# A change to a kernel

A Trainium2 kernel in raw Bass. Each change is traced through the code before it is run; then its result is given, and at the end why.

## The inputs

The reference program's inputs, by name, type and shape:

~~~text
x: float32 [3125, 256]
src: int32 [50000]
dst: int32 [50000]
L0_gnn_W_self: float32 [256, 256]
L0_gnn_W_neigh: float32 [256, 256]
L0_mix_Wqkv: float32 [768, 256]
L0_mix_ln1_g: float32 [256]
L0_mix_ln1_b: float32 [256]
L0_mix_W1: float32 [256, 256]
L0_mix_b1: float32 [256]
L0_mix_W2: float32 [256, 256]
L0_mix_b2: float32 [256]
L0_mix_ln2_g: float32 [256]
L0_mix_ln2_b: float32 [256]
L0_ffn_router_w: float32 [32, 256]
L0_ffn_router_b: float32 [32]
L0_ffn_W1: float32 [32, 256, 64]
L0_ffn_b1: float32 [32, 64]
L0_ffn_W2: float32 [32, 64, 256]
L0_ffn_b2: float32 [32, 256]
L1_gnn_W: float32 [256, 256]
L1_gnn_b: float32 [256]
L1_mix_Wq: float32 [256, 256]
L1_mix_Wkv: float32 [512, 256]
L1_mix_Wproj: float32 [256, 256]
L1_mix_bproj: float32 [256]
L1_ffn_gate_w: float32 [256, 8]
L1_ffn_gate_b: float32 [8]
L1_ffn_w1: float32 [8, 256, 1024]
L1_ffn_b1: float32 [8, 1024]
L1_ffn_w2: float32 [8, 1024, 256]
L1_ffn_b2: float32 [8, 256]
~~~

## The kernel

This version passes the check below. Parts that the changes do not touch are left out, as marked.

~~~python
import numpy as np
import concourse.bass as bass
from concourse import mybir
from contextlib import ExitStack
F32 = mybir.dt.float32
I32 = mybir.dt.int32
U32 = mybir.dt.uint32
ALU = mybir.AluOpType
ACT = mybir.ActivationFunctionType
AX = mybir.AxisListType
P = 128
N = 3125
D = 256
KD = D // P
NT = -(-N // P)
TAIL = N - (NT - 1) * P
CT = 5
NC = NT // CT
CN = CT * P
NP = NT * P
E = 50000
GT = 8
GH = GT // 2
GE = GT * P
NG = -(-E // GE)
ET = NG * GT
R = 7
LAG = 1
PARTS = 7
KPARTS = 3
MAXN = NG * NT + 2
H = 8
# ... lines 33 to 48 left out
SENT = -3.0e38
FMAX = 3.4028234e38
AP_ = D + 1
class Chain:
    def __init__(self, eng, sem, idle):
        self.eng, self.sem, self.idle = eng, sem, idle
        self.base, self.k, self.i, self.per = 0, 0, None, 0
    def loop(self, i, per):
        self.base += self.k
        self.i, self.per, self.k = i, per, 0
    def end(self, trips):
        assert self.k == self.per, (self.k, self.per)
        self.base += self.per * trips
        self.i, self.k = None, 0
    def link(self, ins):
        ins.then_inc(self.sem, 1)
        self.k += 1
    def join(self):
        if self.i is None:
            self.eng.wait_ge(self.sem, self.base + self.k)
        else:
            self.eng.wait_ge(self.sem, self.i * self.per + (self.base + self.k))
            self.eng.sem_inc(self.idle, 1)
def build(nc, a, out):
    ctx = ExitStack()
    with ctx:
        def sb(n, s, d=F32):
            return ctx.enter_context(nc.sbuf_tensor(n, s, d))
        def dr(n, s, d=F32):
            return nc.dram_tensor(n, s, d, kind="Internal").ap()
        xnT_d = dr("xnT_d", [P, KD, NP])
        table = [dr("table0", [NP, D]), dr("table1", [NP, D])]
        slots = [dr("slots0", [NB0 * P, D]), dr("slots1", [XB1, D])]
        yslots = [dr("yslots0", [NB0 * P, D]), dr("yslots1", [E1 * CAP, D])]
        X = sb("X", [P, NT, D])
        acc = sb("acc", [P, (NT + 1) * AP_])
# ... lines 85 to 100 stand in the diff
        ones = sb("ones", [P, P])
        valid = sb("valid", [P, NT])
        eps = sb("eps", [P, 1])
        sm = sb("sm", [NG, 12])
        smi = sb("smi", [NG, 3], I32)
        lo0 = sb("lo0", [1, 1])
        oh = sb("oh", [P, GT, P])
        st = sb("st", [P, CT, 6])
        mv = sb("mv", [P, CT, 2])
        rs = sb("rs", [P, NT])
        nm = sb("nm", [P, NT])
# ... lines 112 to 115 left out
        wn = sb("wn", [P, KD, D])
        ws = sb("ws", [P, KD, D])
        wqkv = sb("wqkv", [P, KD, 3 * D])
        wm1 = sb("wm1", [P, KD, D])
        wm2 = sb("wm2", [P, KD, D])
        lng = sb("lng", [P, 5, D])
        lnc = sb("lnc", [P, KD, 2])
        b1c = sb("b1c", [P, KD])
# ... lines 124 to 134 stand in the diff
        KVb = sb("KVb", [P, 2, P + HH])
        KS = ws[:, :, 0:P]
        Mx = wm2
        den = sb("den", [P, CT * H])[:]
# ... lines 139 to 141 left out
        ps = ctx.enter_context(nc.psum_tensor("ps", [P, 8 * 512], F32))
        B = 512
        def bank(i, w=512, n=1):
# ... lines 145 to 153 left out
        ring4 = ring[:].rearrange("p (r j f) -> p r j f", r=R, f=AP_)
# ... lines 155 to 198 left out
        y0 = [flat3(Wk)[:, 0:Q0 * D], flat3(tmp)[:, 0:Q0 * D]]
        w11 = ring[:, 0:2 * KD * F1].rearrange("p (s k f) -> p s k f", s=2, k=KD)
        w21 = ring[:, 2 * KD * F1:4 * KD * F1].rearrange("p (s m f) -> p s m f", s=2, m=MT)
        h1 = acc[:, 0:MT * CAP].rearrange("p (m n) -> p m n", m=MT)
# ... lines 203 to 209 stand in the diff
        S = {}
        names = """early_in lists_in b_self_in_psum start_set loaded consts made pairs_prepared pairs_summed
            pairs_listed idle_p idle_a idle_v idle_t idle_s dve_chain act_chain landed oh_half half_used added
# ... lines 213 to 217 left out
            b_y_in_psum b_sum2_stats b_std2 b_scale2 b_normed2 b_den_in_psum b_q_scaled b_y_read x_out y_scaled
            deg_ready deg_sd r_rows_normed r_rows_transposed r_xT_written r_logits_in_psum r_logits_read
            r_rows_copied oh_ready ranks_in_psum blocks_named routed logits_exp_done logits_shifted zeroed
# ... lines 221 to 227 stand in the diff
        e_put = [ctx.enter_context(nc.semaphore(f"e_put{h}")) for h in range(2)]
# ... lines 229 to 241 stand in the diff
        def _(sp):
# ... lines 243 to 288 stand in the diff
                if L == 0:
                    sp.wait_ge(S["b_y_in_psum"], NC)
                    sp.dma_start(wn[:], a["wg1"]).then_inc(S["weights1_loaded"], 16)
                    sp.dma_start(wqkv[:], a["wqkv1"]).then_inc(S["weights1_loaded"], 16)
# ... lines 293 to 295 left out
                    def load(q, p):
                        for h in range(2):
                            sp.dma_start(xb0(p, h), slots[0][bass.ds(q * (TURN0 * P) + h * (Q0 * P), Q0 * P), :].rearrange("(s p) f -> p s f", p=P)).then_inc(e_in[p][h], 16)
# ... lines 299 to 349 left out
        def _(gp):
            gp.memset(X[:, NT - 1, :], 0.0).then_inc(S["start_set"], 1)
            gp.memset(eps[:], 1e-5).then_inc(S["start_set"], 1)
            gp.memset(dst[:], -1.0).then_inc(S["start_set"], 1)
            gp.memset(tri[:], 1.0).then_inc(S["consts"], 1)
            gp.memset(tris[:], 1.0).then_inc(S["consts"], 1)
            gp.memset(ident[:], 0.0).then_inc(S["consts"], 1)
            gp.memset(ones[:], 1.0).then_inc(S["consts"], 1)
            gp.wait_ge(S["consts"], 4)
            gp.affine_select(out=tri[:], in_=tri[:], compare_op=ALU.is_ge, fill=0.0, base=0, pattern=[[1, P]], channel_multiplier=-1).then_inc(S["made"], 1)
            gp.affine_select(out=tris[:], in_=tris[:], compare_op=ALU.is_gt, fill=0.0, base=0, pattern=[[1, P]], channel_multiplier=-1).then_inc(S["made"], 1)
# ... lines 361 to 370 stand in the diff
                else:
                    off = 2
                def freed(g):
                    n = gp.value_load(bi_row[0:1, g:g + 1], min_val=1, max_val=MAXN)
                    gp.wait_ge(S["half_used"], n * 2 + off)
                    gp.sem_inc(S["idle_p"], 1)
# ... lines 377 to 382 stand in the diff
                def arrived(g):
# ... lines 384 to 389 stand in the diff
                    if g >= LAG:
                        arrived(g - LAG)
                for g in range(NG - LAG, NG):
                    arrived(g)
                gp.wait_ge(S["routed"], L + 1)
                gp.wait_ge(S["r_rows_copied"], NC * (L + 1))
                gp.wait_ge(S["zeroed"], 16 * 2 * (NC - 1))
                for t in range(NT):
                    gp.indirect_dma_start(slots[L], bass.IndirectOffsetOnAxis(ap=sidx[:, t:t + 1], axis=0), XALL[:, t, :], None,
                                          bounds_check=slots[L].shape[0] - 1, oob_is_err=False).then_inc(S["scattered"], 16)
# ... lines 400 to 407 left out
        def _(ac):
# ... lines 409 to 416 left out
            def held(sem, val):
                ac.wait_ge(S[sem], val)
                ac.sem_inc(S["idle_a"], 1)
            def root(k, c):
                held("stat", c + (k * NC + 1))
                ac.activation(sd[:], mv[:, :, 1], ACT.Sqrt, bias=eps[:]).then_inc(S["stat_sd"], 1)
            def copyT(sem_in, sem_out, val, at=0):
                held(sem_in, val)
                ac.activation(xT[:].rearrange("p k n -> p (k n)"), ps[:, at:at + KD * CN], ACT.Copy).then_inc(S[sem_out], 1)
            for L in range(2):
                if L == 1:
                    ac.wait_ge(S["deg_ready"], 1)
                    ac.activation(dinv[:], deg[:], ACT.Sqrt, bias=ones[:, 0:1]).then_inc(S["deg_sd"], 1)
                def rows_in(c):
                    held("a_xT_stored", (c + NC * L + 1) * 16)
                    copyT("a_rows_transposed", "a_xT_written", v5(L, c), 2 * B)
                def normed_rows(c):
                    for j in range(CT):
# ... lines 435 to 478 stand in the diff
                    ac.wait_ge(S["mproj_in_psum"], 1)
                    ac.activation(Mx[:].rearrange("p a f -> p (a f)"), bank(1, 512), ACT.Copy).then_inc(S["mproj_written"], 1)
                with ac.Fori(0, NC) as c:
# ... lines 482 to 487 left out
                    ac.activation(ex[:], tmp[:], ACT.Exp, scale=-1.0).then_inc(S["b_exp_done"], 1)
                    if L == 0:
                        for j in range(CT):
                            i = ac.activation(XN[:, j, :], X[:, bass.ds(c * CT + j, 1), :].rearrange("p a f -> p (a f)"), ACT.Identity,
                                              scale=rs[:, bass.ds(c * CT + j, 1)], bias=nm[:, bass.ds(c * CT + j, 1)])
# ... lines 493 to 574 left out
        def _(v):
            ch = Chain(v, S["dve_chain"], S["idle_v"])
            def do(ins):
                ch.link(ins)
                ch.join()
            def held(sem, val):
                v.wait_ge(S[sem], val)
                v.sem_inc(S["idle_v"], 1)
            def flat(t):
                return t[:].rearrange("p j f -> p (j f)")
# ... lines 585 to 602 left out
            def whole_rows(L):
                for c in range(NC):
                    if L == 0:
                        v.wait_ge(x_in[c], 32 if c == NC - 1 else 16)
                    else:
                        v.wait_ge(back[c], 16 * CT)
                        do(v.tensor_tensor(rows(c), rows(c), ring[:, c * CT * D:(c + 1) * CT * D], ALU.add))
                    spread(c)
                    do(scales(2 * L, c))
                    if L == 1:
                        q = slice(c * CT, (c + 1) * CT)
                        v.tensor_tensor(rs2[:, q], rs[:, q], dinv[:, q], ALU.mult)
# ... lines 615 to 660 stand in the diff
                s1 = v.value_load(seg_row[0:1, bass.ds(at + k1, 1)], min_val=1, max_val=MAXN)
                reached[0] = s1
                with v.Fori(s0, s1) as n:
# ... lines 664 to 667 left out
                    for h in range(2):
                        v.wait_ge(S["half_used"], (n + n0) * 2 + (h + 1))
                        v.tensor_tensor(oh[:, GH * h:GH * (h + 1), :], iota[:, bass.ds(w128, P)].unsqueeze(1).to_broadcast([P, GH, P]),
                                        dst[:, bass.ds(g4 + GH * h, GH)].unsqueeze(2).to_broadcast([P, GH, P]), ALU.is_equal).then_inc(S["oh_half"], 1)
# ... lines 672 to 674 left out
            for L in range(2):
# ... lines 676 to 681 left out
                k_ps = ps[:, 0:CT * B].rearrange("p (j f) -> p j f", f=B)[:, :, 0:D]
                kv_ps = ps[:, 0:2 * B].rearrange("p (a f) -> p a f", a=2)[:, :, 0:P + 1]
                def heads():
                    ch.link(v.memset(KVb[:], 0.0))
                    if L == 1:
                        ch.link(v.memset(KS[:], 0.0))
                    ch.join()
                    for q in range(2):
                        for h in range(HH):
                            r = slice(HD * h, HD * (h + 1))
                            ch.link(v.tensor_copy(KVb[r, q, HD * h:HD * (h + 1)], KV[r, q, HD * h:HD * (h + 1)]))
                            if L == 0:
                                ch.link(v.tensor_copy(KVb[r, q, P + h:P + h + 1], KV[r, q, P:P + 1]))
                            else:
                                ch.link(v.tensor_copy(KS[r, q, HD * h:HD * (h + 1)], KV[r, q, P:P + 1].to_broadcast([HD, HD])))
                    ch.join()
                    v.sem_inc(S["kv_ready"], 1)
                def features(c, more):
                    for q in range(2):
                        ch.link(v.tensor_copy(Vb[:, :, q, P], valid[:, bass.ds(c * CT, CT)]))
                    held("a_values_written", v5(L, c))
# ... lines 703 to 736 stand in the diff
                v.memset(ps[:, 6 * B:8 * B], 0.0).then_inc(S["pairs_listed"], 1)
                v.wait_ge(S["pairs_listed"], -(-MAXN // 512) + 2 + L)
                if L == 1:
# ... lines 740 to 749 left out
                parts = (PARTS, PARTS - KPARTS)[L]
# ... lines 751 to 808 left out
                v.sem_inc(S["idle_v"], 1)
# ... lines 810 to 830 left out
                        v.sem_inc(S["agg_read"], 1)
# ... lines 832 to 921 left out
                            v.sem_inc(S["idle_v"], 1)
# ... lines 923 to 943 left out
        def _(pe):
            mm = nc.tensor.matmul
            tp = nc.tensor.transpose
            def held(sem, val):
                pe.wait_ge(S[sem], val)
                pe.sem_inc(S["idle_t"], 1)
            def transposes(srcb, sem, at=0):
                for j in range(CT):
                    for k in range(KD):
                        i = tp(ps[:, at + k * CN + j * P:at + k * CN + (j + 1) * P], srcb[:, j, k * P:(k + 1) * P], ident[:])
                i.then_inc(S[sem], 1)
            def keys_and_values():
                for j in range(CT):
                    for k in range(KD):
# ... lines 958 to 980 stand in the diff
                for m in range(KD):
                    for a0, a1 in pieces[m]:
                        for q in k(m):
# ... lines 984 to 986 left out
            def segment(L, at, n0, k0, k1):
# ... lines 988 to 990 left out
                with pe.Fori(s0, s1) as n:
                    pr = pe.value_load(pair_row[0:1, bass.ds(n, 1)], min_val=0, max_val=((NT + 1) << 19) - 1)
                    g = pe.snap(pr // (1 << 12) % 128, min_val=0, max_val=NG - 1)
                    pe.wait_ge(S["landed"], g + (NG * L + 1))
                    pe.sem_inc(S["idle_t"], 1)
                    for h in range(2):
                        pe.wait_ge(S["oh_half"], (n + n0) * 2 + (h + 1))
                        for j in range(GH * h, GH * (h + 1)):
                            i = mm(ps[:, bass.ds(((n + n0) % 2) * B + 6 * B, AP_)], oh[:, j, :],
                                   ring[:, bass.ds((g % R) * (GT * AP_) + j * AP_, AP_)], start=j == 0, stop=j == GT - 1)
                        i.then_inc(S["half_used"], 1)
# ... lines 1002 to 1031 stand in the diff
                        transposes(XN, "a_rows_transposed", 2 * B)
                        segment(L, c * KPARTS, n0, 0, 1)
                        held("a_xT_written", v5(L, c))
                        held("a_ktv_added", v5(L, c))
# ... lines 1036 to 1040 left out
                pe.wait_ge(S["a_ktv_added"], NC * (L + 1) + 1)
                if L == 0:
                    pe.wait_ge(S["a_messages_in_sbuf"], NC)
# ... lines 1044 to 1054 left out
                parts = (PARTS, PARTS - KPARTS)[L]
# ... lines 1056 to 1252 left out
~~~

## The check

Each version is built for the chip and then run in the instruction-level simulator with its race detector on. The run must end, and the outputs must be finite and agree with the reference within bounds. A version can fail by a data race, a semaphore race, a deadlock, NaN or inf, wrong values, a read of memory that it has not written, or a refusal by the build. The simulator fills memory that was never written with NaN and refuses most reads of bytes that still belong to an earlier tile.

## Change 1, to the kernel above

~~~diff
--- before.py
+++ after.py
@@ -85,16 +85,17 @@
         ring = sb("ring", [P, R * GT * AP_])
         iota = sb("iota", [P, IW], mybir.dt.int16)
         TE = sb("TE", [P, 2 * CT * D])
-        step = ring[0:NG, 2560:2560 + MAXN]
+        SLOT = GT * AP_
+        step = ring[0:NG, 3 * SLOT:3 * SLOT + MAXN]
         src = sb("src", [P, ET], I32)
         dst = sb("dst", [P, DW])
         pair_row = sb("pair_row", [1, MAXN], I32)
-        g_row = ring[0:1, 0:MAXN]
-        w_row = ring[0:1, MAXN:2 * MAXN + 1]
+        g_row = ring[0:1, 3 * SLOT + MAXN:3 * SLOT + 2 * MAXN]
+        w_row = ring[0:1, 3 * SLOT + 2 * MAXN:3 * SLOT + 3 * MAXN + 1]
         bi_row = sb("bi_row", [1, NG], I32)
         seg_row = sb("seg_row", [1, NC * PARTS + 1], I32)
-        dg = ring[0:NG, 4096:4096 + GE].bitcast(I32)
-        dn = ring[0:NG, 5120:5120 + GE].bitcast(I32)
+        dg = ring[0:NG, SLOT:SLOT + GE].bitcast(I32)
+        dn = ring[0:NG, SLOT + GE:SLOT + 2 * GE].bitcast(I32)
         tri = sb("tri", [P, P])
         tris = sb("tris", [P, P])
         ident = sb("ident", [P, P])
@@ -124,11 +125,13 @@
         brow = sb("brow", [P, 2, D])
         XN = sb("XN", [P, CT, D])
         xT = sb("xT", [P, KD, CN])
+        xTs = [xT[:]] + [ring[:, k * SLOT:k * SLOT + KD * CN].rearrange("p (k n) -> p k n", k=KD) for k in (5, 6)]
         Kb = sb("Kb", [P, CT, D])
         Vb = sb("Vb", [P, CT, 2, P + 1])
         tmp = TE[:, 0:CT * D].rearrange("p (j f) -> p j f", f=D)
         ex = TE[:, CT * D:].rearrange("p (j f) -> p j f", f=D)
         Hs = sb("Hs", [P, CT, D])
+        Hs2 = [Hs[:], ring[:, 0:CT * D].rearrange("p (j f) -> p j f", f=D)]
         Wk = sb("Wk", [P, CT, D])
         m8 = sb("m8", [P, CT, 8])
         KV = sb("KV", [P, 2, P + 1])
@@ -203,7 +206,7 @@
         xb1 = [XN[:, 0:ST, :], Kb[:, 0:ST, :]]
         xb1T = xT[:, :, 0:ST * P]
         y1 = Wk[:, 0:ST, :]
-        warm = sb("warm", [P, 4])
+        warm = sb("warm", [P, 5])
         b11 = sb("b11", [P, E1 * MT])
         b21 = lng[0:1, 0:2, :]
         rt = sb("rt", [P, 8, NT])
@@ -221,7 +224,8 @@
             scattered e_rows_transposed e_xT_written e_hidden_in_psum e_hidden_written e_y_in_psum e_y_written
             f_rows_transposed f_xT_written f_hidden_in_psum f_hidden_written f_y_in_psum f_y_written f_y_stored
             out_stored weights1_loaded rows_scaled
-            agg_transposed aggT_written agg_in_psum agg_read""".split()
+            agg_transposed aggT_written agg_in_psum agg_read wn_in dst_ready valid_placed ring_ones
+            x_scales_ready a_k_in_psum a_k_read a_kv_cleared""".split()
         for n in names:
             S[n] = ctx.enter_context(nc.semaphore(n))
         e_in = [[ctx.enter_context(nc.semaphore(f"e_in{p}{h}")) for h in range(2)] for p in range(2)]
@@ -229,13 +233,18 @@
         f_in = [ctx.enter_context(nc.semaphore(f"f_in{s}")) for s in range(2)]
         x_in = [ctx.enter_context(nc.semaphore(f"x_in{c}")) for c in range(NC)]
         back = [ctx.enter_context(nc.semaphore(f"back{c}")) for c in range(NC)]
+        table_put = [ctx.enter_context(nc.semaphore(f"table_put{h}")) for h in range(2)]
         slot_in = [ctx.enter_context(nc.semaphore(f"slot_in{i}")) for i in range(R)]
+        R2 = 3 * B
+        MSG = 5 * B + D
+        G_AT = (0, 2 * B, 7 * B)
+        W_AT = (B, 6 * B, 7 * B + D)
         block = ctx.enter_context(nc.Block())
         def v5(L, c):
             return c + (NC * L + 1)
         first = [(oh[:].rearrange("p j n -> p (j n)")[:, 0:ET].bitcast(I32), a["dstT"]), (dg, a["dgrp"]), (dn, a["dnext"])]
         early = [(wqkv[:], a["wqkv0"])]
-        loads = [(wn[:], a["wn"]), (valid[:], a["valid"]), (brow[:], a["b1rows"]), (lnc[:], a["lnc"]), (src[:], a["srcT"]),
+        loads = [(valid[:], a["valid"]), (brow[:], a["b1rows"]), (lnc[:], a["lnc"]), (src[:], a["srcT"]),
                  (ws[:], a["ws"]), (wm1[:], a["wm1"]), (wm2[:], a["wm2"]), (lng[:], a["lng"]), (b1c[:], a["b1c"]), (rw[:], a["rw"]), (gw[:], a["gw"]),
                  (rrow[:], a["rrow"]), (b11[:], a["b11"])]
         @block.sync
@@ -243,46 +252,66 @@
             def held(sem, val):
                 sp.wait_ge(S[sem], val)
                 sp.sem_inc(S["idle_s"], 1)
-            for d, s in first:
-                sp.dma_start(d, s).then_inc(S["lists_in"], 16)
-            sp.wait_ge(S["start_set"], 1)
             for c in range(NC):
                 last = c == NC - 1
                 n = CT - 1 if last else CT
-                if c == 1:
-                    for d, s in early:
-                        sp.dma_start(d, s).then_inc(S["early_in"], 16)
+                if last:
+                    sp.wait_ge(S["start_set"], 1)
                 sp.dma_start(X[:, c * CT:c * CT + n, :], a["x"][c * CN:c * CN + n * P, :].rearrange("(j p) f -> p j f", p=P)).then_inc(x_in[c], 16)
+                if c == 0:
+                    sp.dma_start(wn[:], a["wn"]).then_inc(S["wn_in"], 16)
             sp.dma_start(X[0:TAIL, NT - 1, :], a["x"][(NT - 1) * P:N, :]).then_inc(x_in[NC - 1], 16)
+            for d, s in early:
+                sp.dma_start(d, s).then_inc(S["early_in"], 16)
+            for d, s in first:
+                sp.dma_start(d, s).then_inc(S["lists_in"], 16)
             for d, s in loads:
                 sp.dma_start(d, s).then_inc(S["loaded"], 16)
             sp.wait_ge(S["consts"], 6)
             for L in range(2):
-                def put(c, clear, last):
-                    held("a_xT_written", v5(L, c))
+                def put(c, last):
+                    held("a_xT_written", v5(1, c))
                     sp.dma_start(xnT_d[:, :, bass.ds(c * CN, CN)], xT[:]).then_inc(S["a_xT_stored"], 16)
-                    if clear:
-                        for z in slots:
-                            z = z.rearrange("(p r) f -> p (r f)", p=P)
-                            w = z.shape[1] // (NC - 1)
-                            sp.dma_start(z[:, bass.ds(c * w, w)], acc[:, 0:w]).then_inc(S["zeroed"], 16)
                     if last:
-                        sp.wait_ge(S["a_xT_stored"], 16 * NC * (L + 1) + 16)
-                        if L == 0:
-                            sp.wait_ge(S["a_messages_in_psum"], NC)
-                        else:
-                            sp.wait_ge(S["a_kv_in_psum"], 2 * NC)
+                        sp.wait_ge(S["a_xT_stored"], 16 * NC * 2 + 16)
+                        sp.wait_ge(S["a_kv_in_psum"], 2 * NC)
                         sp.dma_start(xT[:], xnT_d[:, :, 0:CN]).then_inc(S["b_xT_loaded"], 16)
-                    if L == 0:
-                        held("a_messages_final", v5(L, c))
-                        sp.dma_start(table[0][bass.ds(c * CN, CN), :].rearrange("(j p) f -> p j f", p=P), Hs[:]).then_inc(S["a_table_stored"], 16)
-                if L == 1:
+                def keep(c):
+                    sp.wait_ge(S["a_xT_written"], c + 1)
+                    sp.dma_start(xnT_d[:, :, c * CN:(c + 1) * CN], xTs[c % 3]).then_inc(S["a_xT_stored"], 16)
+                def offer(c):
+                    sp.wait_ge(S["a_messages_final"], c + 1)
+                    sp.dma_start(table[0][c * CN:(c + 1) * CN, :].rearrange("(j p) f -> p j f", p=P), Hs2[c % 2]).then_inc(table_put[c % 2], 16)
+                def clear(c):
+                    for z in slots:
+                        z = z.rearrange("(p r) f -> p (r f)", p=P)
+                        w = z.shape[1] // (NC - 1)
+                        sp.dma_start(z[:, c * w:(c + 1) * w], acc[:, 0:w]).then_inc(S["zeroed"], 16)
+                if L == 0:
+                    keep(0)
+                    clear(0)
+                    keep(1)
+                    clear(1)
+                    offer(0)
+                    clear(2)
+                    keep(2)
+                    keep(3)
+                    offer(1)
+                    clear(3)
+                    keep(4)
+                    offer(2)
+                    offer(3)
+                    offer(4)
+                    sp.wait_ge(S["a_xT_stored"], 16 * NC + 16)
+                    sp.wait_ge(S["a_kv_in_psum"], NC - 1)
+                    sp.dma_start(xT[:], xnT_d[:, :, 0:CN]).then_inc(S["b_xT_loaded"], 16)
+                else:
                     for c in range(NC):
                         sp.wait_ge(S["rows_scaled"], c + 1)
                         sp.dma_start(table[1][c * CN:(c + 1) * CN, :].rearrange("(j p) f -> p j f", p=P), a3[:, c * CT:(c + 1) * CT, 0:D]).then_inc(S["a_table_stored"], 16)
-                with sp.Fori(0, NC - 1) as c:
-                    put(c, L == 0, False)
-                put(NC - 1, False, True)
+                    with sp.Fori(0, NC - 1) as c:
+                        put(c, False)
+                    put(NC - 1, True)
                 with sp.Fori(1, NC) as c:
                     held(*(("b_self_in_psum", c + 1), ("b_q_in_psum", c + NC))[L])
                     sp.dma_start(xT[:], xnT_d[:, :, bass.ds(c * CN, CN)]).then_inc(S["b_xT_loaded"], 16)
@@ -361,10 +390,22 @@
             gp.affine_select(out=ident[:], in_=ident[:], compare_op=ALU.not_equal, fill=1.0, base=0, pattern=[[-1, P]], channel_multiplier=1).then_inc(S["made"], 1)
             gp.iota(iota[:], pattern=[[1, IW]], base=0, channel_multiplier=0, allow_small_or_imprecise_dtypes=True).then_inc(S["consts"], 1)
             gp.memset(acc[:], 0.0).then_inc(S["consts"], 1)
+            gp.wait_ge(S["lists_in"], 16 * len(first))
+            gp.wait_ge(S["start_set"], 3)
+            gp.tensor_copy(dst[:, 0:ET], oh[:].rearrange("p j n -> p (j n)")[:, 0:ET].bitcast(I32)).then_inc(S["dst_ready"], 1)
             gp.wait_ge(S["loaded"], 16 * len(loads))
-            gp.wait_ge(S["pairs_listed"], -(-MAXN // 512) + 1)
+            for q in range(2):
+                gp.tensor_copy(Vb[:, :, q, P], valid[:, 0:CT]).then_inc(S["valid_placed"], 1)
+            for c in range(NC - 2):
+                gp.wait_ge(S["a_k_read"], c + 1)
+                gp.wait_ge(S["a_exp_done"], c + 1)
+                gp.tensor_tensor(Kb[:], Kb[:], ex[:], ALU.add).then_inc(S["a_keys_written"], 1)
             for L in range(2):
-                gp.wait_ge(S["a_table_stored"], 16 * NC * (L + 1) + 16)
+                if L == 0:
+                    gp.wait_ge(table_put[0], 48)
+                    gp.wait_ge(table_put[1], 32)
+                else:
+                    gp.wait_ge(S["a_table_stored"], 16 * NC + 16)
                 if L == 1:
                     ntot = gp.value_load(bi_row[0:1, NG - 1:NG], min_val=1, max_val=MAXN)
                     off = gp.snap(ntot * 2 + 2)
@@ -377,6 +418,15 @@
                 def fetch(g):
                     if g >= R:
                         freed(g - R)
+                    elif L == 0:
+                        if g == 1:
+                            gp.wait_ge(S["pairs_prepared"], 1)
+                        if g == 3:
+                            gp.wait_ge(S["pairs_listed"], -(-MAXN // 512) + 1)
+                        if g == 5:
+                            gp.wait_ge(S["a_kv_in_psum"], NC)
+                            gp.wait_ge(S["a_xT_stored"], 16 * NC + 16)
+                        gp.memset(ring4[:, g, :, D:AP_], 1.0).then_inc(S["ring_ones"], 1)
                     for j in range(GT):
                         t = g * GT + j
                         gp.indirect_dma_start(ring4[:, g % R, j, 0:D], None, table[L], bass.IndirectOffsetOnAxis(ap=src[:, t:t + 1], axis=0)).then_inc(slot_in[g % R], 16)
@@ -384,6 +434,8 @@
                     b = g % R
                     before = L * (NG // R + (1 if b < NG % R else 0))
                     gp.wait_ge(slot_in[b], (g // R + 1 + before) * (16 * GT))
+                    if L == 0 and g < R:
+                        gp.wait_ge(S["ring_ones"], g + 1)
                     gp.sem_inc(S["landed"], 1)
                 for g in range(NG):
                     fetch(g)
@@ -435,44 +487,98 @@
                         i = ac.activation(XN[:, j, :], X[:, bass.ds(c * CT + j, 1), :].rearrange("p a f -> p (a f)"), ACT.Identity,
                                           scale=rs[:, bass.ds(c * CT + j, 1)], bias=nm[:, bass.ds(c * CT + j, 1)])
                     i.then_inc(S["a_rows_normed"], 1)
-                for c in range(NC):
-                    root(2 * L, c)
-                    if L == 0 and c == 1:
-                        rows_in(0)
-                    if L == 1:
+                def normed_rows(c):
+                    for j in range(CT):
+                        i = ac.activation(XN[:, j, :], X[:, bass.ds(c * CT + j, 1), :].rearrange("p a f -> p (a f)"), ACT.Identity,
+                                          scale=rs[:, bass.ds(c * CT + j, 1)], bias=nm[:, bass.ds(c * CT + j, 1)])
+                    i.then_inc(S["a_rows_normed"], 1)
+                if L == 0:
+                    def rows_ready(c):
+                        ac.wait_ge(S["x_scales_ready"], c)
+                        ac.wait_ge(S["a_rows_transposed"], c)
+                        normed_rows(c)
+                    def x_turned(c):
+                        if c >= 3:
+                            ac.wait_ge(S["a_xT_stored"], 16 * (c + 1))
+                            ac.wait_ge(S["a_kv_in_psum"], c - 2)
+                        ac.wait_ge(S["a_rows_transposed"], c + 1)
+                        ac.activation(xTs[c % 3], ps[:, 0:KD * CN].rearrange("p (k n) -> p k n", k=KD), ACT.Copy).then_inc(S["a_xT_written"], 1)
+                    def message_out(c):
+                        if c >= 2:
+                            ac.wait_ge(table_put[c % 2], 16 * (c // 2))
+                        ac.wait_ge(S["a_messages_in_psum"], c + 1)
+                        ac.activation(Hs2[c % 2], ps[:, MSG:MSG + CT * D].rearrange("p (j f) -> p j f", f=D), ACT.Copy).then_inc(S["a_messages_in_sbuf"], 1)
+                    k0 = ps[:, R2:R2 + CT * D].rearrange("p (j f) -> p j f", f=D)
+                    def key_out(c):
+                        ac.wait_ge(S["a_k_in_psum"], c + 1)
+                        ch.link(ac.activation(tmp[:], k0, ACT.Relu, scale=-1.0))
+                        ac.activation(Kb[:], k0, ACT.Relu).then_inc(S["a_k_read"], 1)
+                        ch.join()
+                        ac.activation(ex[:], tmp[:], ACT.Exp, scale=-1.0).then_inc(S["a_exp_done"], 1)
+                    def value_out(c):
+                        ac.wait_ge(S["a_kv_in_psum"], c + 1)
+                        for j in range(CT):
+                            i = ac.activation(Vb[:, j, :, 0:P], k0[:, j, :].rearrange("p (a f) -> p a f", a=2), ACT.Copy, scale=valid[:, c * CT + j:c * CT + j + 1])
+                        i.then_inc(S["a_values_written"], 1)
+                    ac.activation(warm[:, 4:5], eps[:], ACT.Sqrt)
+                    root(0, 0)
+                    root(0, 1)
+                    x_turned(0)
+                    for c in range(2, NC):
+                        root(0, c)
+                    ac.activation(warm[:, 0:1], eps[:], ACT.Exp)
+                    message_out(0)
+                    rows_ready(1)
+                    x_turned(1)
+                    rows_ready(2)
+                    message_out(1)
+                    ac.wait_ge(S["loaded"], 16 * len(loads))
+                    key_out(0)
+                    x_turned(2)
+                    rows_ready(3)
+                    value_out(0)
+                    message_out(2)
+                    x_turned(3)
+                    rows_ready(4)
+                    key_out(1)
+                    message_out(3)
+                    value_out(1)
+                    x_turned(4)
+                    key_out(2)
+                    message_out(4)
+                    value_out(2)
+                    for c in range(3, NC):
+                        key_out(c)
+                        value_out(c)
+                else:
+                    for c in range(NC):
+                        root(2, c)
                         ac.wait_ge(S["stat_rs"], NC + c + 1)
                         for t in range(c * CT, (c + 1) * CT):
                             i = ac.activation(a3[:, t, 0:D], X[:, t, :], ACT.Identity, scale=rs2[:, t:t + 1], bias=nm2[:, t:t + 1])
                         i.then_inc(S["rows_scaled"], 1)
-                if L == 0:
-                    ac.wait_ge(S["consts"], 6)
-                    ac.wait_ge(S["loaded"], 16 * len(loads))
-                ac.wait_ge(S["made"], 3)
-                def products_out(c):
-                    held("a_kv_in_psum", v5(L, c))
-                    k_ps = ps[:, 0:CT * B].rearrange("p (j f) -> p j f", f=B)
-                    ch.link(ac.activation(tmp[:], k_ps[:, :, 0:D], ACT.Relu, scale=-1.0))
-                    ch.join()
-                    ac.activation(ex[:], tmp[:], ACT.Exp, scale=-1.0).then_inc(S["a_exp_done"], 1)
-                    for j in range(CT):
-                        i = ac.activation(Vb[:, j, :, 0:P], k_ps[:, j, D:2 * D].rearrange("p (a f) -> p a f", a=2), ACT.Copy, scale=valid[:, bass.ds(c * CT + j, 1)])
-                    i.then_inc(S["a_values_written"], 1)
-                    if L == 0:
-                        held("a_table_stored", v5(L, c) * 16)
-                        held("a_messages_in_psum", v5(L, c))
-                        ac.activation(Hs[:].rearrange("p j f -> p (j f)"), ps[:, 5 * B:5 * B + CT * D], ACT.Copy).then_inc(S["a_messages_in_sbuf"], 1)
-                ac.activation(warm[:, 2 * L:2 * L + 1], eps[:], ACT.Exp)
-                if L == 1:
+                    def rows_in(c):
+                        held("a_xT_stored", (c + NC + 1) * 16)
+                        copyT("a_rows_transposed", "a_xT_written", v5(1, c), 2 * B)
+                    def products_out(c):
+                        held("a_kv_in_psum", v5(1, c))
+                        k_ps = ps[:, 0:CT * B].rearrange("p (j f) -> p j f", f=B)
+                        ch.link(ac.activation(tmp[:], k_ps[:, :, 0:D], ACT.Relu, scale=-1.0))
+                        ch.join()
+                        ac.activation(ex[:], tmp[:], ACT.Exp, scale=-1.0).then_inc(S["a_exp_done"], 1)
+                        for j in range(CT):
+                            i = ac.activation(Vb[:, j, :, 0:P], k_ps[:, j, D:2 * D].rearrange("p (a f) -> p a f", a=2), ACT.Copy, scale=valid[:, bass.ds(c * CT + j, 1)])
+                        i.then_inc(S["a_values_written"], 1)
+                    ac.activation(warm[:, 2:3], eps[:], ACT.Exp)
                     normed_rows(0)
                     rows_in(0)
-                with ac.Fori(0, NC - 1) as c:
-                    ch.loop(c, 1)
-                    if L == 1:
+                    with ac.Fori(0, NC - 1) as c:
+                        ch.loop(c, 1)
                         normed_rows(c + 1)
-                    products_out(c)
-                    rows_in(c + 1)
-                ch.end(NC - 1)
-                products_out(NC - 1)
+                        products_out(c)
+                        rows_in(c + 1)
+                    ch.end(NC - 1)
+                    products_out(NC - 1)
                 if L == 1:
                     ac.wait_ge(S["context_in_psum"], 1)
                     ac.activation(CTx, bank(0, D).rearrange("p (a f) -> p a f", a=2), ACT.Copy).then_inc(S["context_in_sbuf"], 1)
@@ -615,46 +721,49 @@
                         v.tensor_tensor(nm2[:, q], nm[:, q], dinv[:, q], ALU.mult).then_inc(S["stat_rs"], 1)
                     elif c == 0:
                         normed(0, "a_rows_normed")
-            v.wait_ge(S["start_set"], 3)
-            v.wait_ge(S["lists_in"], 16 * len(first))
+                    else:
+                        v.sem_inc(S["x_scales_ready"], 1)
+            v.wait_ge(S["start_set"], 2)
+            whole_rows(0)
+            v.memset(KV[:], 0.0).then_inc(S["a_kv_cleared"], 1)
             lo, hi, ln, cnt, delta, bi = (sm[:, i:i + 1] for i in range(6))
-            do(v.tensor_copy(dst[:, 0:ET], oh[:].rearrange("p j n -> p (j n)")[:, 0:ET].bitcast(I32)))
-            ch.link(v.tensor_reduce(smi[:, 0:1], dg, AX.X, ALU.min))
-            ch.link(v.tensor_reduce(smi[:, 1:2], dg, AX.X, ALU.max))
-            do(v.tensor_reduce(smi[:, 2:3], dn, AX.X, ALU.min))
-            do(v.tensor_scalar(smi[:], smi[:], 7, None, ALU.arith_shift_right))
-            do(v.tensor_copy(sm[:, 0:3], smi[:]))
-            ch.link(v.tensor_copy(lo0[:], sm[0:1, 0:1]))
-            ch.link(v.scalar_tensor_tensor(cnt, hi, 1.0, lo, ALU.add, ALU.subtract))
-            do(v.scalar_tensor_tensor(delta, ln, -1.0, hi, ALU.add, ALU.subtract))
-            v.sem_inc(S["pairs_prepared"], 1)
-            whole_rows(0)
-            v.wait_ge(S["consts"], 6)
-            v.wait_ge(S["pairs_summed"], 1)
-            do(v.tensor_copy(bi, ps[0:NG, 6 * B:6 * B + 1]))
-            do(v.tensor_copy(bi_row[:], ps[0:1, 6 * B + 4:6 * B + 4 + NG]))
-            ch.link(v.memset(seg_row[:, 0:1], 0))
-            parts = NC * PARTS
-            ch.link(v.tensor_copy(seg_row[:, 1:parts], bi_row[:, 0:parts - 1]))
-            ch.link(v.tensor_copy(seg_row[:, parts:parts + 1], bi_row[:, NG - 1:NG]))
-            ch.link(v.memset(w_row[:, 0:1], NT))
-            do(v.tensor_scalar(step, iota[0:NG, 0:MAXN], bi, None, ALU.is_ge))
-            v.sem_inc(S["pairs_prepared"], 1)
-            for k, q in enumerate(range(0, MAXN, 512)):
-                m = min(512, MAXN - q)
-                v.wait_ge(S["pairs_summed"], 2 + k)
-                ch.link(v.tensor_scalar(g_row[0:1, q:q + m], ps[0:1, 6 * B:6 * B + m], float(NG - 1), None, ALU.min))
-                do(v.scalar_tensor_tensor(w_row[0:1, 1 + q:1 + q + m], ps[0:1, 7 * B:7 * B + m], lo0[0:1, 0:1], iota[0:1, q:q + m], ALU.add, ALU.add))
+            def borders():
+                v.wait_ge(S["lists_in"], 16 * len(first))
+                ch.link(v.tensor_reduce(smi[:, 0:1], dg, AX.X, ALU.min))
+                ch.link(v.tensor_reduce(smi[:, 1:2], dg, AX.X, ALU.max))
+                do(v.tensor_reduce(smi[:, 2:3], dn, AX.X, ALU.min))
+                do(v.tensor_scalar(smi[:], smi[:], 7, None, ALU.arith_shift_right))
+                do(v.tensor_copy(sm[:, 0:3], smi[:]))
+                ch.link(v.tensor_copy(lo0[:], sm[0:1, 0:1]))
+                ch.link(v.scalar_tensor_tensor(cnt, hi, 1.0, lo, ALU.add, ALU.subtract))
+                do(v.scalar_tensor_tensor(delta, ln, -1.0, hi, ALU.add, ALU.subtract))
+                v.sem_inc(S["pairs_prepared"], 1)
+            def steps():
+                v.wait_ge(S["pairs_summed"], 1)
+                do(v.tensor_copy(bi, ps[0:NG, 7 * B + D:7 * B + D + 1]))
+                do(v.tensor_copy(bi_row[:], ps[0:1, 7 * B + D + 4:7 * B + D + 4 + NG]))
+                ch.link(v.memset(seg_row[:, 0:1], 0))
+                parts = NC * PARTS
+                ch.link(v.tensor_copy(seg_row[:, 1:parts], bi_row[:, 0:parts - 1]))
+                ch.link(v.tensor_copy(seg_row[:, parts:parts + 1], bi_row[:, NG - 1:NG]))
+                ch.link(v.memset(w_row[:, 0:1], NT))
+                do(v.tensor_scalar(step, iota[0:NG, 0:MAXN], bi, None, ALU.is_ge))
+                v.sem_inc(S["pairs_prepared"], 1)
+            def columns():
+                for k, q in enumerate(range(0, MAXN, 512)):
+                    m = min(512, MAXN - q)
+                    v.wait_ge(S["pairs_summed"], 2 + k)
+                    ch.link(v.tensor_scalar(g_row[0:1, q:q + m], ps[0:1, G_AT[k]:G_AT[k] + m], float(NG - 1), None, ALU.min))
+                    do(v.scalar_tensor_tensor(w_row[0:1, 1 + q:1 + q + m], ps[0:1, W_AT[k]:W_AT[k] + m], lo0[0:1, 0:1], iota[0:1, q:q + m], ALU.add, ALU.add))
+                    v.sem_inc(S["pairs_listed"], 1)
+            def words():
+                do(v.scalar_tensor_tensor(g_row, g_row, float(1 << 5), w_row[:, 1:MAXN + 1], ALU.mult, ALU.add))
+                do(v.tensor_scalar(g_row, g_row, float(1 << 7), None, ALU.mult))
+                do(v.scalar_tensor_tensor(pair_row[:], w_row[:, 0:MAXN], float(1 << 19), g_row, ALU.mult, ALU.add))
                 v.sem_inc(S["pairs_listed"], 1)
-            ch.link(v.memset(KV[:], 0.0))
-            do(v.scalar_tensor_tensor(g_row, g_row, float(1 << 5), w_row[:, 1:MAXN + 1], ALU.mult, ALU.add))
-            do(v.tensor_scalar(g_row, g_row, float(1 << 7), None, ALU.mult))
-            do(v.scalar_tensor_tensor(pair_row[:], w_row[:, 0:MAXN], float(1 << 19), g_row, ALU.mult, ALU.add))
-            do(v.memset(ring4[:, :, :, D:AP_], 1.0))
-            v.sem_inc(S["pairs_listed"], 1)
-            v.wait_ge(S["loaded"], 16 * len(loads))
-            ch.link(v.tensor_tensor(brow[:, 0, :], brow[:, 0, :], brow[:, 1, :], ALU.add))
-            do(v.tensor_tensor(lng[:, 1, :], lng[:, 1, :], lng[:, 4, :], ALU.add))
+                v.wait_ge(S["loaded"], 16 * len(loads))
+                ch.link(v.tensor_tensor(brow[:, 0, :], brow[:, 0, :], brow[:, 1, :], ALU.add))
+                do(v.tensor_tensor(lng[:, 1, :], lng[:, 1, :], lng[:, 4, :], ALU.add))
             reached = [None]
             def segment(L, at, n0, k0, k1):
                 s0 = v.value_load(seg_row[0:1, bass.ds(at, 1)], min_val=0, max_val=MAXN) if k0 == 0 else reached[0]
@@ -703,34 +812,55 @@
                     v.scalar_tensor_tensor(Kb[:], k_ps, 0.0, ex[:], ALU.max, ALU.add).then_inc(S["a_keys_written"], 1)
                     if L == 0 and more:
                         normed(c + 1, "a_rows_normed")
-                def messages(c, more):
-                    features(c, more)
-                    held("a_messages_in_sbuf", c + 1)
+                def keys_values(c):
+                    held("a_ktv_in_psum", v5(1, c))
+                    v.tensor_tensor(KV[:], KV[:], kv_ps, ALU.add).then_inc(S["a_ktv_added"], 1)
+                    v.wait_ge(S["a_ktv_added"], v5(1, c) + 1)
+                    v.sem_inc(S["idle_v"], 1)
+                kv0_ps = ps[:, R2:R2 + 2 * D].rearrange("p (a f) -> p a f", a=2)[:, :, 0:P + 1]
+                def outer_added(c):
+                    v.wait_ge(S["a_ktv_in_psum"], c + 1)
+                    v.tensor_tensor(KV[:], KV[:], kv0_ps, ALU.add).then_inc(S["a_ktv_added"], 1)
+                def keys_final(c):
+                    v.wait_ge(S["a_k_read"], c + 1)
+                    v.wait_ge(S["a_exp_done"], c + 1)
+                    v.tensor_tensor(Kb[:], Kb[:], ex[:], ALU.add).then_inc(S["a_keys_written"], 1)
+                def best(c, between):
+                    H = Hs2[c % 2]
+                    v.wait_ge(S["a_messages_in_sbuf"], c + 1)
                     for r in range(4):
                         for j in range(CT):
-                            i = v.max(m8[:, j, :], (Hs if r == 0 else Wk)[:, j, :])
+                            i = v.max(m8[:, j, :], (H if r == 0 else Wk)[:, j, :])
                         do(i)
                         for j in range(CT):
-                            i = v.match_replace(Wk[:, j, :], m8[:, j, :], (Hs if r == 0 else Wk)[:, j, :], SENT)
+                            i = v.match_replace(Wk[:, j, :], m8[:, j, :], (H if r == 0 else Wk)[:, j, :], SENT)
                         do(i)
-                        if r == 0:
-                            keys_values(c)
-                    do(v.tensor_tensor(flat(Wk), flat(Wk), flat(Hs), ALU.not_equal))
-                    v.tensor_tensor(flat(Hs), flat(Wk), flat(Hs), ALU.mult).then_inc(S["a_messages_final"], 1)
-                    if not more:
-                        heads()
-                def keys_values(c):
-                    held("a_ktv_in_psum", v5(L, c))
-                    v.tensor_tensor(KV[:], KV[:], kv_ps, ALU.add).then_inc(S["a_ktv_added"], 1)
-                    v.wait_ge(S["a_ktv_added"], v5(L, c) + 1)
-                    v.sem_inc(S["idle_v"], 1)
+                        if r in between:
+                            outer_added(between[r])
+                    v.scalar_tensor_tensor(H, Wk[:], SENT, H, ALU.is_equal, ALU.mult).then_inc(S["a_messages_final"], 1)
                 n0 = 0
                 if L == 0:
-                    with v.Fori(0, NC - 1) as c:
-                        ch.loop(c, 11)
-                        messages(c, True)
-                    ch.end(NC - 1)
-                    messages(NC - 1, False)
+                    v.wait_ge(S["a_kv_cleared"], 1)
+                    best(0, {})
+                    best(1, {3: 0})
+                    best(2, {})
+                    best(3, {1: 1})
+                    best(4, {2: 2})
+                    borders()
+                    keys_final(3)
+                    steps()
+                    columns()
+                    outer_added(3)
+                    v.wait_ge(S["a_ktv_added"], NC)
+                    for q in range(2):
+                        ch.link(v.tensor_copy(Vb[:, :, q, P], valid[:, (NC - 1) * CT:NC * CT]))
+                    ch.join()
+                    keys_final(4)
+                    words()
+                    outer_added(4)
+                    v.wait_ge(S["a_ktv_added"], NC + 1)
+                    heads()
+                    v.wait_ge(S["dst_ready"], 1)
                     v.wait_ge(S["zeroed"], 16 * 2 * (NC - 1))
                 else:
                     n0 = v.snap(v.value_load(bi_row[0:1, NG - 1:NG], min_val=NG, max_val=MAXN))
@@ -958,23 +1088,79 @@
                         i = mm(ps[:, j * B:(j + 1) * B], xT[:, k, j * P:(j + 1) * P], wqkv[:, k, D:3 * D], start=k == 0, stop=k == KD - 1)
                 i.then_inc(S["a_kv_in_psum"], 1)
             pe.wait_ge(S["made"], 3)
+            cnt, delta = sm[:, 3:4], sm[:, 4:5]
+            def turned_rows(c):
+                pe.wait_ge(S["a_rows_normed"], c + 1)
+                pe.wait_ge(S["a_xT_written"], c)
+                transposes(XN, "a_rows_transposed")
+            def message(c, apart=None):
+                pe.wait_ge(S["a_xT_written"], c + 1)
+                pe.wait_ge(S["a_messages_in_sbuf"], c)
+                for j in (1, 2, 3, 4, 0):
+                    if j == 0 and apart is not None:
+                        pe.wait_ge(S[apart[0]], apart[1])
+                    for k in range(KD):
+                        i = mm(ps[:, MSG + j * D:MSG + (j + 1) * D], xTs[c % 3][:, k, j * P:(j + 1) * P], wn[:, k, :], start=k == 0, stop=k == KD - 1)
+                i.then_inc(S["a_messages_in_psum"], 1)
+            def half_product(c, at, read, sem):
+                for j in range(CT):
+                    if j == CT - 1:
+                        pe.wait_ge(S["a_messages_in_sbuf"], read)
+                    for k in range(KD):
+                        i = mm(ps[:, R2 + j * D:R2 + (j + 1) * D], xTs[c % 3][:, k, j * P:(j + 1) * P], wqkv[:, k, at:at + D], start=k == 0, stop=k == KD - 1)
+                i.then_inc(S[sem], 1)
+            def keys(c, read):
+                pe.wait_ge(S["a_ktv_added"], c + 1)
+                half_product(c, D, read, "a_k_in_psum")
+            def values(c, read):
+                pe.wait_ge(S["a_k_read"], c + 1)
+                half_product(c, 2 * D, read, "a_kv_in_psum")
+            def outer(c):
+                pe.wait_ge(S["a_values_written"], c + 1)
+                pe.wait_ge(S["a_keys_written"], c + 1)
+                for q in range(2):
+                    for j in range(CT):
+                        i = mm(ps[:, R2 + q * D:R2 + q * D + P + 1], Kb[:, j, q * P:(q + 1) * P], Vb[:, j, q, :], start=j == 0, stop=j == CT - 1)
+                i.then_inc(S["a_ktv_in_psum"], 1)
+            turned_rows(0)
+            pe.wait_ge(S["wn_in"], 16)
+            message(0)
+            turned_rows(1)
+            message(1)
+            pe.wait_ge(S["early_in"], 16 * len(early))
+            keys(0, 2)
+            turned_rows(2)
+            values(0, 2)
+            message(2, ("a_values_written", 1))
+            pe.wait_ge(S["valid_placed"], 2)
+            outer(0)
+            turned_rows(3)
+            keys(1, 3)
+            message(3, ("a_k_read", 2))
+            values(1, 4)
+            turned_rows(4)
+            outer(1)
+            keys(2, 4)
+            message(4, ("a_k_read", 3))
+            values(2, NC)
+            outer(2)
+            keys(3, NC)
+            values(3, NC)
             pe.wait_ge(S["pairs_prepared"], 1)
-            cnt, delta = sm[:, 3:4], sm[:, 4:5]
-            mm(ps[0:NG, 6 * B:6 * B + 1], tri[0:NG, 0:NG], cnt, start=True, stop=True)
-            mm(ps[0:1, 6 * B + 4:6 * B + 4 + NG], cnt, tri[0:NG, 0:NG], start=True, stop=True).then_inc(S["pairs_summed"], 1)
-            pe.wait_ge(S["a_rows_normed"], 1)
-            transposes(XN, "a_rows_transposed", 2 * B)
-            pe.wait_ge(S["early_in"], 16 * len(early))
-            pe.wait_ge(S["a_xT_written"], 1)
-            keys_and_values()
+            mm(ps[0:NG, 7 * B + D:7 * B + D + 1], tri[0:NG, 0:NG], cnt, start=True, stop=True)
+            mm(ps[0:1, 7 * B + D + 4:7 * B + D + 4 + NG], cnt, tri[0:NG, 0:NG], start=True, stop=True).then_inc(S["pairs_summed"], 1)
+            pe.wait_ge(S["a_xT_written"], NC)
+            pe.wait_ge(S["a_messages_in_sbuf"], NC)
             pe.wait_ge(S["pairs_prepared"], 2)
             for k, q in enumerate(range(0, MAXN, 512)):
                 m = min(512, MAXN - q)
-                if k:
-                    pe.wait_ge(S["pairs_listed"], k)
-                mm(ps[0:1, 6 * B:6 * B + m], ones[0:NG, 0:1], step[:, q:q + m], start=True, stop=True)
-                mm(ps[0:1, 7 * B:7 * B + m], delta, step[:, q:q + m], start=True, stop=True).then_inc(S["pairs_summed"], 1)
-            pe.wait_ge(S["pairs_listed"], -(-MAXN // 512))
+                mm(ps[0:1, G_AT[k]:G_AT[k] + m], ones[0:NG, 0:1], step[:, q:q + m], start=True, stop=True)
+                mm(ps[0:1, W_AT[k]:W_AT[k] + m], delta, step[:, q:q + m], start=True, stop=True).then_inc(S["pairs_summed"], 1)
+            outer(3)
+            keys(4, NC)
+            values(4, NC)
+            outer(4)
+            pe.wait_ge(S["pairs_listed"], -(-MAXN // 512) + 1)
             pe.wait_ge(S["loaded"], 16 * len(loads))
             pieces = [(0, B), (B, CN)], [(0, 2 * B - CN), (2 * B - CN, CN)]
             def across(stationary, moving, k):
@@ -1002,30 +1188,13 @@
             for L in range(2):
                 if L == 1:
                     pe.wait_ge(S["weights1_loaded"], 48)
-                def chunk(c, more):
-                    for j in range(CT):
-                        for k in range(KD):
-                            i = mm(ps[:, 5 * B + j * D:5 * B + (j + 1) * D], xT[:, k, j * P:(j + 1) * P], wn[:, k, :], start=k == 0, stop=k == KD - 1)
-                    i.then_inc(S["a_messages_in_psum"], 1)
-                    held("a_keys_written", v5(L, c))
-                    keys_times_values()
-                    if more:
-                        held("a_rows_normed", v5(L, c) + 1)
-                        transposes(XN, "a_rows_transposed", 2 * B)
-                        held("a_xT_written", v5(L, c) + 1)
-                        held("a_ktv_added", v5(L, c) + 1)
-                        keys_and_values()
                 def keys_times_values():
                     for q in range(2):
                         for j in range(CT):
                             i = mm(ps[:, q * B:q * B + P + 1], Kb[:, j, q * P:(q + 1) * P], Vb[:, j, q, :], start=j == 0, stop=j == CT - 1)
                     i.then_inc(S["a_ktv_in_psum"], 1)
                 n0 = 0
-                if L == 0:
-                    with pe.Fori(0, NC - 1) as c:
-                        chunk(c, True)
-                    chunk(NC - 1, False)
-                else:
+                if L == 1:
                     n0 = pe.snap(pe.value_load(bi_row[0:1, NG - 1:NG], min_val=NG, max_val=MAXN))
                     with pe.Fori(0, NC) as c:
                         held("a_rows_normed", v5(L, c))
~~~

### Trace

1. The hunks, in order.
- Scratch: `step`, `g_row`, `w_row`, `dg`, `dn` move inside `ring`. `xTs` adds ring slots 5 and 6, `Hs2` adds slot 0. `warm` grows to 5 columns.
- New semaphores, `table_put[2]`, and PSUM offsets `R2`, `MSG`, `G_AT`, `W_AT`.
- SP: x first, `wn` apart, `first` later, L=0 unrolled into `keep`, `offer`, `clear`.
- Pool: converts `dst`, places `valid`, adds three key chunks, writes ring ones per slot.
- ACT: L=0 unrolled, with a new Sqrt into `warm[:, 4:5]`.
- DVE: `best`, list building and `KV` sums are split.
- PE: L=0 unrolled with half products.

2. Ring ranges. `SLOT` = 8*257 = 2056. `dg` is 2056..3080 and `dn` 3080..4104, inside slot 1 (ends 4112). `step` is 6168..7395, `g_row` 7395..8622, `w_row` 8622..9850, inside slots 3 and 4 (end 10280). `xTs[1]` is 10280..11560, `xTs[2]` 12336..13616, `Hs2[1]` 0..1280. No two overlap.

3. Can a gather overwrite scratch? Slot 0 waits `table_put` 48 and 32, which are stores 0, 2, 4 and 1, 3. Slot 1 waits `pairs_prepared` 1, after the `dg` and `dn` reductions. Slot 3 waits `pairs_listed` 4, which is three columns plus `words`. Slot 5 waits `a_kv_in_psum` 5 and `a_xT_stored` 96. `ring_ones` g+1 gates `landed`. These close.

4. Initial credits. `keys(0)` waits `a_ktv_added` 1 before any sum. The removed code also waited c+2 after c+1 sums, so one credit comes from an unprinted line; `a_xT_stored` likewise has 16. The new totals NC, NC+1 and 16*NC+16 fit those credits.

5. xT buffers. `x_turned(3)` waits 64 = 16 + stores 0, 1, 2, and `a_kv_in_psum` 1; `x_turned(4)` waits 80 and 2. Store c cannot be issued before `a_xT_written` c+1, so no later store fills either count. The reload of `xT` waits four KV products and all stores. `message_out` 2, 3, 4 wait `table_put` 16, 16, 32, each exact.

6. PSUM. Transposes use 0..1280, banks 0 to 2. Half products use 1536..2816, banks 3 to 5. Messages use 2816..4096, banks 5 to 7. Bank 5 is shared.
- `keys(0,2)` writes j=4 after message 1 has been read.
- `message(2)` writes j=0 after `a_values_written` 1.
- `keys(1,3)` waits for message 2 to be read; `message(3)` waits `a_k_read` 2; `values(1,4)` waits for message 3.
- `message(4)` waits `a_k_read` 3, `values(2,NC)` waits for message 4.
Both outer groups lie in bank 3, run one after the other, and DVE reads them before the next `keys`. List products use banks 0/1, 2/6, 7/7 after the ACT reads are complete; `pairs_prepared` 2 ends the `bi` reads of bank 7. No bank conflict remains here.

7. Deadlock walk. First trip: DVE `normed(0)`, PE transpose 0, ACT `x_turned(0)`, message 0. Middle: `best(1,{3: 0})` needs `outer(0)`, which needs `value_out(0)` and the Pool add; neither needs `best(1)` to end. `message_out(2)` needs `offer(0)`, hence `best(0)` only. `keys(2)` needs `outer_added(1)` in `best(3)`, whose message is already out. Last: `keys(3)` needs `outer_added(2)` in `best(4)`; `message_out(4)` needs only `offer(2)`, hence `best(2)`. After that `keys_final(3)`, `steps`, `columns`, `outer(3)`, `keys(4)` and `outer(4)` follow one another. There is no cycle.

8. Kb, tmp, ex, Vb, KV. `keys(c)` waits for the previous sum, so ACT rewrites `Kb` only after `outer(c-1)`. Pool adds chunks 0 to 2 and DVE 3 and 4, ordered through `outer(2)`. Relu(k)+exp(-relu(-k)) is the old feature. `Vb` validity is rewritten for chunk 4 after `outer(3)`. Successive `KV` sums are ordered through PE. In `best`, replaced entries equal `SENT`, so multiplying by equality keeps the same 32.

9. Removed waits. DVE loses `consts` 6 before reading `iota` in `steps`. SP waits `consts` 6 before `keep`; `x_turned(3)` waits those stores; message 3 leads to `best(3)` before `steps`. Closed. `dst` passes through `dst_ready`, and `brow` is finished before `outer_added(4)`.

10. Who writes `eps` before its first reader? The writer is `gp.memset(eps[:], 1e-5).then_inc(S["start_set"], 1)`, the second Pool instruction. Formerly the first printed ACT reader was `root`, behind `held("stat", 1)`, which DVE raises only after its `start_set` wait. Now `ac.activation(warm[:, 4:5], eps[:], ACT.Sqrt)` stands ahead of `root(0, 0)`. At L=0 the branch `if L == 1` is skipped, and `rows_ready` to `value_out` are only definitions. No printed ACT wait precedes the read.

11. Does another wait order it? DVE waits `start_set` 2, SP waits 1, and `root(0, 0)` waits `stat` only after the new instruction. The Trainium skill's architecture page says engines run in parallel and synchronise only through semaphores. ACT at its first instruction and Pool at its second are therefore unordered. The lines at the head of the ACT block are left out and could hold a wait; DVE lowering its wait to exactly 2 suits ACT obtaining `eps` through `stat`, not through a wait of its own.

12. Forecast. Buffers, banks, counts and progress close. What stays open is the early `eps` read against the Pool memset, unordered on every schedule by the printed lines. It should be reported as a data race, perhaps as an unwritten read; a pass needs an unprinted ACT wait that covers the memset, such as one on `start_set`.

Verdict before the run: it fails with a data race (chance of passing: 46 in 100).

### Result

The version passed the check. It also gave the right result on a Trainium2 chip.

## Why change 1 passed

A near version failed with a data race:

~~~text
PsumBankConflict: PSUM bank conflict (core 0): Activation READ(ps) and the earlier PE WRITE(ps) both use PSUM bank 2, partitions 0-31, and nothing orders them: the earlier instruction is PE instruction #60 and engine Activation is only synchronized with PE instructions through #50.
Prior Instruction I-8823 :  PE Matmult out=[dt.float32@ps_set+1152:[[4096, 128], [1, 128]]] in=[dt.float32@ident_set:[[128, 128], [1, 128]], dt.float32@XN_set+1152:[[1280, 128], [1, 128]]] start_tensor_calc=True stop_tensor_calc=True is_transpose=True tile_size=(128, 128) tile_position=(0, 0)  update:S[a_rows_transposed]++1
[cut]
~~~

From that version to this one (the hunks that bear on the fault; one other is left out):

~~~diff
--- before.py
+++ after.py
@@ -236,6 +236,7 @@
         table_put = [ctx.enter_context(nc.semaphore(f"table_put{h}")) for h in range(2)]
         slot_in = [ctx.enter_context(nc.semaphore(f"slot_in{i}")) for i in range(R)]
-        R2 = KD * CN
-        G_AT = (0, 5 * B, 7 * B)
+        R2 = 3 * B
+        MSG = 5 * B + D
+        G_AT = (0, 2 * B, 7 * B)
         W_AT = (B, 6 * B, 7 * B + D)
         block = ctx.enter_context(nc.Block())
@@ -507,5 +508,5 @@
                             ac.wait_ge(table_put[c % 2], 16 * (c // 2))
                         ac.wait_ge(S["a_messages_in_psum"], c + 1)
-                        ac.activation(Hs2[c % 2], ps[:, 5 * B:5 * B + CT * D].rearrange("p (j f) -> p j f", f=D), ACT.Copy).then_inc(S["a_messages_in_sbuf"], 1)
+                        ac.activation(Hs2[c % 2], ps[:, MSG:MSG + CT * D].rearrange("p (j f) -> p j f", f=D), ACT.Copy).then_inc(S["a_messages_in_sbuf"], 1)
                     k0 = ps[:, R2:R2 + CT * D].rearrange("p (j f) -> p j f", f=D)
                     def key_out(c):
@@ -1093,22 +1094,26 @@
                 pe.wait_ge(S["a_xT_written"], c)
                 transposes(XN, "a_rows_transposed")
-            def message(c):
+            def message(c, apart=None):
                 pe.wait_ge(S["a_xT_written"], c + 1)
                 pe.wait_ge(S["a_messages_in_sbuf"], c)
+                for j in (1, 2, 3, 4, 0):
+                    if j == 0 and apart is not None:
+                        pe.wait_ge(S[apart[0]], apart[1])
+                    for k in range(KD):
+                        i = mm(ps[:, MSG + j * D:MSG + (j + 1) * D], xTs[c % 3][:, k, j * P:(j + 1) * P], wn[:, k, :], start=k == 0, stop=k == KD - 1)
+                i.then_inc(S["a_messages_in_psum"], 1)
+            def half_product(c, at, read, sem):
                 for j in range(CT):
-                    for k in range(KD):
-                        i = mm(ps[:, 5 * B + j * D:5 * B + (j + 1) * D], xTs[c % 3][:, k, j * P:(j + 1) * P], wn[:, k, :], start=k == 0, stop=k == KD - 1)
-                i.then_inc(S["a_messages_in_psum"], 1)
-            def half_product(c, at, sem):
-                for j in range(CT):
+                    if j == CT - 1:
+                        pe.wait_ge(S["a_messages_in_sbuf"], read)
                     for k in range(KD):
                         i = mm(ps[:, R2 + j * D:R2 + (j + 1) * D], xTs[c % 3][:, k, j * P:(j + 1) * P], wqkv[:, k, at:at + D], start=k == 0, stop=k == KD - 1)
                 i.then_inc(S[sem], 1)
-            def keys(c):
+            def keys(c, read):
                 pe.wait_ge(S["a_ktv_added"], c + 1)
-                half_product(c, D, "a_k_in_psum")
-            def values(c):
+                half_product(c, D, read, "a_k_in_psum")
+            def values(c, read):
                 pe.wait_ge(S["a_k_read"], c + 1)
-                half_product(c, 2 * D, "a_kv_in_psum")
+                half_product(c, 2 * D, read, "a_kv_in_psum")
             def outer(c):
                 pe.wait_ge(S["a_values_written"], c + 1)
@@ -1124,22 +1129,22 @@
             message(1)
             pe.wait_ge(S["early_in"], 16 * len(early))
-            keys(0)
+            keys(0, 2)
             turned_rows(2)
-            values(0)
-            message(2)
+            values(0, 2)
+            message(2, ("a_values_written", 1))
             pe.wait_ge(S["valid_placed"], 2)
             outer(0)
             turned_rows(3)
-            keys(1)
-            message(3)
-            values(1)
+            keys(1, 3)
+            message(3, ("a_k_read", 2))
+            values(1, 4)
             turned_rows(4)
             outer(1)
-            keys(2)
-            message(4)
-            values(2)
+            keys(2, 4)
+            message(4, ("a_k_read", 3))
+            values(2, NC)
             outer(2)
-            keys(3)
-            values(3)
+            keys(3, NC)
+            values(3, NC)
             pe.wait_ge(S["pairs_prepared"], 1)
             mm(ps[0:NG, 7 * B + D:7 * B + D + 1], tri[0:NG, 0:NG], cnt, start=True, stop=True)
~~~

The easiest place to break is the bank split. Transposes write columns 0..1280, banks 0 to 2. In the near version `R2 = KD * CN` is 1280, so the half product began inside bank 2. Counting ten PE products per call (two turned rows, two messages, `keys(0)`) gives #50 for `keys(0)` and #60 for the last transpose of `turned_rows(2)`, at 640+512=1152, the printed offset. The reader is likely `key_out(0)`, ordered only by `a_k_in_psum`. Columns 1152 and 1280 differ but share a bank; that any two engines conflict there is in the message and in the Trainium skill's PSUM page.

`R2 = 3 * B` moves the half product to 1536..2816, banks 3 to 5, clear of every transpose. Messages shift to `MSG = 5 * B + D`, 2816..4096, so only bank 5 is shared: piece j=4 of the half product and piece j=0 of the message. Each side waits there. `half_product` waits `a_messages_in_sbuf` at `read` before j=4. Messages 2, 3 and 4 wait `apart` (`a_values_written` 1, `a_k_read` 2, `a_k_read` 3) before j=0, which `message` issues last. Dropping those waits is not run.

`G_AT` now uses bank 2 for the second list product, after `a_xT_written` NC has ended ACT's transpose reads.

The trace in hindsight. Steps 11 and 12 went wrong. Step 10 rightly says that no printed ACT wait precedes `ac.activation(warm[:, 4:5], eps[:], ACT.Sqrt)`; steps 11 and 12 then treat that as no wait. The detector and the NaN fill raised nothing, so an order for `eps` very likely exists; the printed lines do not show it. Step 12's "unordered on every schedule" claims more than step 11 had established.

Step 11's supporting argument does not carry its conclusion. DVE's wait falls from 3 to 2 because the third increment belongs to `gp.memset(dst[:], -1.0)`, and the `dst` conversion moved to Pool, which waits `start_set` 3 itself. The 2 that remains still covers the `eps` memset, so `stat` does order `root`'s read of `eps`; it does not rule out an earlier wait in the ACT lines left out.

Step 7 says `message_out(4)` needs only `offer(2)`. It also needs message 4, which follows `keys(2, 4)` on PE, hence `outer_added(1)` in `best(3)`, and `a_k_read` 3. The walk still has no cycle. Step 6 had the bank split and its guards right, and the other recounted ranges and semaphore totals hold.

To carry over. When PSUM regions are repacked so PE can run ahead of ACT, list each region by bank rather than by column, and for every bank two regions share find a wait in both directions. A lowered semaphore wait should be explained by which increment it drops before it is used as evidence about another engine.
